# A change to a kernel

A Trainium2 kernel in raw Bass. Each change is traced through the code before it is run; then its result is given, and at the end why.

## The inputs

From the reference program:

~~~python
kernel_name = 'mk_cond_seq_d4_seqx_r8_e91cf3'
~~~

The reference program's inputs, by name, type and shape:

~~~text
x: float32 [32, 128, 128]
itok_B_6_14: int32 [32]
condB_dt: float32 [32]
itok_B_34_63: int32 [32]
fside_Bx16xSxS_0: float32 [32, 16, 128, 128]
itok_B_0_15: int32 [32]
mask_Bx1xSxS_bk0: bool [32, 1, 128, 128]
L0_cond_ln_g: float32 [128]
L0_cond_ln_b: float32 [128]
L0_cond_subj_emb: float32 [32, 64]
L0_cond_hyp_w1: float32 [64, 128]
L0_cond_hyp_b1: float32 [128]
L0_cond_hyp_w2: float32 [128, 128]
L0_cond_hyp_b2: float32 [128]
L0_cond_sty_w1: float32 [128, 64]
L0_cond_sty_b1: float32 [64]
L0_cond_sty_w2: float32 [64, 256]
L0_cond_sty_b2: float32 [256]
L0_cond_router_w: float32 [128, 8]
L0_cond_exp_w1: float32 [8, 128, 512]
L0_cond_exp_b1: float32 [8, 512]
L0_cond_exp_w2: float32 [8, 512, 128]
L0_cond_exp_b2: float32 [8, 128]
L1_cond_A_grid: float32 [2, 128, 128]
L1_cond_B_grid: float32 [3, 128, 128]
L2_cond_W_ada: float32 [128, 256]
L2_cond_b_ada: float32 [256]
L2_cond_Wq: float32 [128, 128]
L2_cond_bq: float32 [128]
L2_cond_Wk: float32 [128, 128]
L2_cond_bk: float32 [128]
L2_cond_Wv: float32 [128, 128]
L2_cond_bv: float32 [128]
L2_cond_Wo: float32 [128, 128]
L2_cond_bo: float32 [128]
L2_cond_W1: float32 [128, 512]
L2_cond_b1: float32 [512]
L2_cond_W2: float32 [512, 128]
L2_cond_b2: float32 [128]
L2_cond_g2: float32 [128]
L2_cond_beta2: float32 [128]
L3_cond_down_W: float32 [32, 128]
L3_cond_down_b: float32 [32]
L3_cond_up_W: float32 [128, 32]
L3_cond_up_b: float32 [128]
L3_cond_expert_W: float32 [16, 32, 32]
L3_cond_expert_b: float32 [16, 32]
L3_cond_domain_emb: float32 [16, 32]
L3_cond_ln_gamma: float32 [128]
L3_cond_ln_beta: float32 [128]
~~~

## The kernel

This version passes the check below. Parts that the changes do not touch are left out, as marked.

~~~python
import math
from contextlib import ExitStack
import numpy as np
import concourse.bass as bass
from concourse import mybir
ALU = mybir.AluOpType
ACT = mybir.ActivationFunctionType
F32 = mybir.dt.float32
BF16 = mybir.dt.bfloat16
I32 = mybir.dt.int32
U32 = mybir.dt.uint32
U8 = mybir.dt.uint8
AX_X = mybir.AxisListType.X
B, S, D = 32, 128, 128
G = 4
NG = B // G
HID_BANKS = (3, 4, 2, 7)
N = G * S
E, FF = 8, 512
FC = FF // 128
H, HD = 16, 8
HQ = 4
A, ED = 32, 16
SE, SH = 64, 128
MASKED = -1e30
TWO_PI = 2.0 * math.pi
ROUND = 12582912.0
PI_HI = 6.28125
PI_MID = 0.0019340515136718750
PI_LO = TWO_PI - PI_HI - PI_MID
COLS = {}
# ... lines 32 to 36 left out
NCOL = sum(w for _, w in COLS.values())
MATS = {}
for _name, _width in (("ident", 128), ("gradT", 128), ("ngradT", 128), ("hgrad2T", 128), ("A0", 128), ("B0", 128),
                      ("A1T", 128), ("B1T", 128), ("B2T", 128), ("subj", SE), ("hyp_w1", SH), ("hyp_w2", SH),
                      ("sty_w1", SH // 2), ("sty_w2", 2 * D), ("W_ada", 2 * D), ("router", E), ("Wq", D), ("Wk", D),
                      ("Wv", D), ("Wo", D), ("W1", FF), ("W2", FC * D), ("downT", A), ("upT", D), ("expert_b", A),
                      ("domain_emb", A), ("exp_b2", D)):
    MATS[_name] = (sum(w for _, w in MATS.values()), _width)
NMAT = sum(w for _, w in MATS.values())
VEC_A = 7
class Signal:
    def __init__(self, sem, per, ahead=1):
        self.sem, self.per, self.ahead = sem, per, ahead
    def need(self, eng, g, k):
        value = g * self.per + (k + self.ahead)
        if not (isinstance(value, int) and value <= self.ahead):
            eng.wait_ge(self.sem, value)
def build(nc, t, out):
    with ExitStack() as ctx:
        def sb(name, shape, dt=F32):
            return ctx.enter_context(nc.sbuf_tensor(name, shape, dt))
        def sem(name):
            return ctx.enter_context(nc.semaphore(name))
        banks = [ctx.enter_context(nc.psum_tensor(f"bank{i}", [128, 512], F32)) for i in range(8)]
        def bank4(i):
            return banks[i][:, :].rearrange("p (b n) -> p b n", b=G)
        cols = sb("cols", [128, NCOL])
        mats = sb("mats", [128, NMAT])
        moe_w = sb("moe_w", [128, 4 * E * FF], BF16)
        parts = moe_w[:, :].rearrange("p (k n) -> p k n", k=4)
        w1_hi, w1_lo = (parts[:, k, :].rearrange("p (e f) -> p e f", e=E) for k in (0, 1))
        w2_hi, w2_lo = (parts[:, k, :].rearrange("p (e c d) -> p e c d", e=E, c=FC) for k in (2, 3))
        kh = moe_w[:, :].bitcast(F32).rearrange("p (h b s) -> p h b s", h=H, b=G)
        xall = sb("xall", [128, B, D])
        rows = sb("rows", [128, 4, D])
        ids = sb("ids", [128, 3, B], I32)
        dt_row = sb("dt_row", [128, B])
        mask_u8 = sb("mask_u8", [128, B, S], U8)
        ident_bf = sb("ident_bf", [128, 128], BF16)
        minus_half = sb("minus_half", [128, G])
        expert_w = sb("expert_w", [ED, A, A])
        def col(name, k=0):
            c = COLS[name][0] + k
            return cols[:, c:c + 1]
        def mat(name, k=None, p=128):
            c, w = MATS[name]
            if k is not None:
                c, w = c + 128 * k, 128
            return mats[0:p, c:c + w]
        idf = sb("idf", [128, 3, B])
        onehot = sb("onehot", [128, 2, B])
# ... lines 88 to 145 left out
        xn2 = sb("xn2", [128, G, D])
        xT = sb("xT", [128, G, S])
        xbT = sb("xbT", [128, G, S])
        qT = sb("qT", [128, G, S])
        kT = sb("kT", [128, G, S])
        v0 = sb("v0", [128, G, D])
        vh = sb("vh", [128, G, H, HD + 1])
        bias = sb("bias", [128, 2, H, S])
        sc = sb("sc", [128, 2, H, S])
        w1_in = sc[:, :, :, :].rearrange("p a h s -> p (a h s)")
        w2_in = bias[:, :, :, :].rearrange("p a h s -> p (a h s)")
        mx = sb("mx", [128, 2, H])
        rec = sb("rec", [128, H])
# ... lines 159 to 170 left out
        hd = sb("hd", [A, G, S])
        wc = sb("wc", [A, G, A])
        ec = sb("ec", [A, G])
        h3 = sb("h3", [A + 1, G, S])
        x4 = ring[:, 0, :].rearrange("p (b d) -> p b d", b=G)
        st4 = sb("st4", [128, G, 6])
        mv4 = sb("mv4", [128, G, 2])
        ve4 = sb("ve4", [128, G])
        rs4 = sb("rs4", [128, G])
        xn4 = ring[:, 1, :].rearrange("p (b d) -> p b d", b=G)
        xg = ring[:, 2, :].rearrange("p (b d) -> p b d", b=G)
        xo = ring[:, 3, :].rearrange("p (b d) -> p b d", b=G)
        mask_c = sb("mask_c", [128, G, S], BF16)
        in_small, in_w1, in_w2, in_mask = sem("in_small"), sem("in_w1"), sem("in_w2"), sem("in_mask")
        in_x = [sem(f"in_x{k}") for k in range(2)]
        out_done = sem("out_done")
        in_bias = [sem(f"in_bias{i}") for i in range(2)]
        once = {n: sem("s_" + n) for n in (
            "pool_const", "onehot", "se", "seT", "hyp1", "hyp1T", "hyp2", "hyp2T", "sty1", "sty1T", "sty2",
            "gam_exp", "gam_abs", "gam_ln", "ang", "sin", "silu_e", "silu", "ada", "esel", "invalid", "wtmp", "wsel_mm", "wsel",
            "w1_hi", "w1_lo", "w2_hi", "w2_lo")}
        dve_chain = sem("dve_chain")
        sig, owned = {}, {}
        def signals(owner, per, names, ahead=1):
            for n in names.split():
                sig[n] = Signal(sem(n), per, ahead)
                owned.setdefault(owner, []).append(sig[n])
        signals("dve", 1, "a_var a_xn a_var1 a_hs a_lg a_lge a_gate a_gateT a_b2x")
        signals("pool", 1, "a_rstd a_rstd1")
        signals("act", 1, "a_hT a_exp")
        signals("pe", 1, "a_xnT a_logit a_gT a_b2")
        signals("pe", E * FC, "a_hid_mm", ahead=2)
        signals("act", E * FC, "a_hid", ahead=4)
        signals("dve", E * FC, "a_hi", ahead=2)
        signals("pool", E * FC, "a_lo", ahead=4)
        signals("dve", 1, "a_hs_hi a_hs_lo")
        signals("pe", E, "a_y_mm", ahead=2)
        signals("dve", E, "a_y", ahead=2)
        signals("dve", 1, "b_prodT b_mix b_f1 b_var2 b_xn2 b_xT b_qT b_v b_var3 b_xn3 b_x3 b_dtc b_wc b_mask b_x4 b_var4 b_xn4")
        signals("pool", 1, "b_vh b_a0f b_b0f b_xbT b_rstd2 b_rstd3 b_x2b b_rstd4 b_xg b_xo")
        signals("act", 1, "b_f0 b_kT b_x2 b_h2T b_x3T b_hd b_h3")
        signals("pe", 1, "b_f0T b_t1 b_df b_xn2T b_q_mm b_k_mm b_v_mm b_x2_mm b_xn3T b_ff_mm b_x3T_mm b_down_mm b_exp_mm b_up_mm")
        signals("pe", FC, "b_ff1_mm")
        signals("act", FC, "b_hid2")
        signals("dve", H // HQ, "b_kh")
        signals("dve", G, "c_mx c_cx", ahead=3)
        signals("dve", G * (H // HQ), "c_sc", ahead=4)
        signals("pool", G, "c_sub", ahead=3)
        signals("act", G, "c_exp c_cxT", ahead=3)
        signals("pe", G, "c_ctx_mm c_cxT_mm", ahead=3)
        signals("pe", G * (H // HQ), "c_s_mm", ahead=4)
        signals("pe", G * (H // HQ), "c_pT_mm", ahead=4)
        signals("act", G * (H // HQ), "c_pT", ahead=4)
        signals("dve", VEC_A, "vec_a")
        signals("dve", 1, "a_st0 a_mv0 a_st1 a_mv1 a_amp a_off a_offs")
        signals("dve", 1, "b_f1r b_st2 b_mv2 b_st3 b_mv3 b_st4 b_mv4")
        signals("dve", G, "c_rec", ahead=3)
        def need(eng, name, g, k=1):
            sig[name].need(eng, g, k)
        def did(ins, name):
            ins.then_inc(sig[name].sem, 1)
        def start(eng, owner):
            for s in owned[owner]:
                eng.sem_inc(s.sem, s.ahead)
        def pipeline(eng, passes):
            for i in (-1, 0, 1):
                passes(i, att=i >= 0, prev=i >= 1, tail=False, pre=True)
            with eng.Fori(2, NG - 1) as i:
                passes(i, att=True, prev=True, tail=True, pre=True)
            for i in (NG - 1, NG, NG + 1):
                passes(i, att=i < NG, prev=i <= NG, tail=True, pre=False)
        QB = H // HQ
        def grp(ap, g):
            return ap[:, bass.ds(g * G, G)]
        block = ctx.enter_context(nc.Block())
        @block.sync
        def _(sync):
# ... lines 248 to 257 left out
            sync.sem_inc(out_done, 16)
            sync.dma_start(mask_u8[:, :, :], t["mask"].rearrange("b o q k -> q (b o) k")).then_inc(in_mask, 16)
            def store(g):
                need(sync, "b_xo", g)
                sync.dma_start(out[G * g:G * g + G].rearrange("b s d -> s b d"), xo[:, :, :]).then_inc(out_done, 16)
            for i in range(B):
# ... lines 264 to 268 left out
                if i >= 2:
                    need(sync, "c_sc", 0, QB * (i - 1))
                sync.dma_start(bias[:, i % 2, :, :], t["bias"][i].rearrange("h q k -> q h k")).then_inc(in_bias[i % 2], 16)
            for g in range(NG - 3, NG):
                store(g)
            sync.wait_ge(out_done, 16 * (NG + 1))
        @block.gpsimd
        def _(pool):
# ... lines 277 to 281 left out
            def rstd(g, var, ve, rs, out_sig):
                need(pool, var, g)
                did(pool.tensor_tensor(rs[:, :], ve[:, :], minus_half[:, :], ALU.pow), out_sig)
            pool.wait_ge(once["invalid"], 1)
            pool.tensor_tensor(wtmp[:, :, :], mats[0:A, 0:A].unsqueeze(1).to_broadcast([A, B, A]),
                               invalid[:, :].unsqueeze(2).to_broadcast([A, B, A]), ALU.mult).then_inc(once["wtmp"], 1)
            rstd(0, "a_var", ve0, rs0, "a_rstd")
            pool.wait_ge(once["w2_hi"], 1)
            pool.tensor_tensor(parts[:, 3, :], w2_in, parts[:, 2, :], ALU.subtract).then_inc(once["w2_lo"], 1)
            rstd(0, "a_var1", ve1, rs1, "a_rstd1")
            def low_part(g, i):
                e, c = divmod(i, FC)
                need(pool, "a_hi", g, i + 1)
                need(pool, "a_y_mm", g, e - 1)
                did(pool.tensor_tensor(hid[:, 1, e % 2, c, :], ring[:, i % 4, :], hid[:, 0, e % 2, c, :], ALU.subtract), "a_lo")
            def layer0(g, more):
                for i in range(FC, E * FC):
                    low_part(g, i)
                    if more and i == FC * 3 - 1:
                        rstd(g + 1, "a_var", ve0, rs0, "a_rstd")
                    if more and i == FC * 5 - 1:
                        rstd(g + 1, "a_var1", ve1, rs1, "a_rstd1")
                if more:
                    for i in range(FC):
                        low_part(g + 1, i)
            for i in range(FC):
                low_part(0, i)
            with pool.Fori(0, NG - 1) as g:
                layer0(g, True)
            layer0(NG - 1, False)
            def passes(i, att, prev, tail, pre):
                if pre:
                    need(pool, "b_f0", i + 1)
                    need(pool, "b_mix", i)
                    did(pool.tensor_tensor(a0f[:, :, :], f0[:, :, :], mat("A0").unsqueeze(1).to_broadcast([128, G, D]), ALU.mult), "b_a0f")
                    need(pool, "b_df", i)
                    did(pool.tensor_tensor(b0f[:, :, :], f0[:, :, :], mat("B0").unsqueeze(1).to_broadcast([128, G, D]), ALU.mult), "b_b0f")
                if att:
                    subtract(i, 0)
                    subtract(i, 1)
                if pre:
                    rstd(i + 1, "b_var2", ve2, rs2, "b_rstd2")
                if att:
                    need(pool, "b_v", i)
                    need(pool, "c_ctx_mm", i, 0)
                    for b in range(G):
                        last = pool.tensor_tensor(vh[:, b, :, 0:HD], v0[:, b, :].rearrange("p (h d) -> p h d", h=H),
                                                  rows[:, 0, :].rearrange("p (h d) -> p h d", h=H), ALU.add)
                    did(last, "b_vh")
                if att:
                    need(pool, "b_xT", i)
                    need(pool, "b_x2_mm", i, 0)
                    did(pool.tensor_tensor(xbT[:, :, :], xT[:, :, :], col("bo").unsqueeze(2).to_broadcast([128, G, S]), ALU.add), "b_xbT")
                    subtract(i, 2)
                if prev:
                    rstd(i - 1, "b_var3", ve3, rs3, "b_rstd3")
                if tail:
                    rstd(i - 2, "b_var4", ve4, rs4, "b_rstd4")
                if att:
                    subtract(i, 3)
                if prev:
                    need(pool, "b_x2", i - 1)
                    need(pool, "b_x3", i - 2)
                    did(pool.tensor_tensor(x2b[:, :, :], x2[:, :, :], rows[:, 1, :].unsqueeze(1).to_broadcast([128, G, D]), ALU.add), "b_x2b")
                if tail:
                    need(pool, "b_xn4", i - 2)
                    need(pool, "b_xo", i - 3)
                    did(pool.tensor_tensor(xg[:, :, :], xn4[:, :, :], rows[:, 2, :].unsqueeze(1).to_broadcast([128, G, D]), ALU.mult), "b_xg")
                    need(pool, "b_xg", i - 2)
                    pool.wait_ge(out_done, 16 * (i - 1))
                    did(pool.tensor_tensor(xo[:, :, :], xg[:, :, :], rows[:, 3, :].unsqueeze(1).to_broadcast([128, G, D]), ALU.add), "b_xo")
            def subtract(i, b):
                need(pool, "c_mx", i, b + 1)
                did(pool.tensor_tensor(sc[:, b % 2, :, :], sc[:, b % 2, :, :],
                                       mx[:, b % 2, :].unsqueeze(2).to_broadcast([128, H, S]), ALU.subtract), "c_sub")
            pipeline(pool, passes)
        @block.vector
        def _(dve):
            start(dve, "dve")
            n = 0
            def chain(ins):
                nonlocal n
                n += 1
                ins.then_inc(dve_chain, 1)
                dve.wait_ge(dve_chain, n)
            dve.wait_ge(in_small, 16 * 6)
            dve.tensor_copy(ident_bf[:, :], mat("ident"))
            chain(dve.tensor_copy(idf[:, :, :], ids[:, :, :]))
            dve.tensor_scalar(sp[:, 0, :], idf[:, 2, :], 0.0, None, ALU.is_ge)
            chain(dve.tensor_scalar(sp[:, 1, :], idf[:, 2, :], float(ED - 1), None, ALU.is_le))
            dve.tensor_tensor(valid[:, :], sp[:, 0, :], sp[:, 1, :], ALU.mult)
            dve.tensor_scalar(idf[:, 0, :], idf[:, 0, :], 0.0, 31.0, ALU.max, ALU.min)
            chain(dve.tensor_scalar(idf[:, 2, :], idf[:, 2, :], 0.0, float(ED - 1), ALU.max, ALU.min))
            dve.tensor_scalar(onehot[:, 0, :], idf[:, 0, :], col("row"), None, ALU.is_equal)
            chain(dve.tensor_scalar(onehot[:, 1, :], idf[:, 2, :], col("row"), None, ALU.is_equal))
            dve.tensor_scalar(invalid[:, :], valid[0:A, :], -1.0, 1.0, ALU.mult, ALU.add).then_inc(once["invalid"], 1)
            chain(dve.tensor_tensor(onehot_v[:, :], onehot[0:ED, 1, :], valid[0:ED, :], ALU.mult))
            dve.tensor_scalar(sp[:, 0, :], idf[:, 1, :], 0.01, 4000.0, ALU.mult, ALU.mult).then_inc(once["onehot"], 1)
            dve.wait_ge(once["onehot"], 1)
            chain(dve.tensor_scalar(ang[:, 0, :], sp[:, 0, :], col("freq"), None, ALU.mult))
            chain(dve.tensor_scalar(ang[:, 1, :], ang[:, 0, :], 1.0 / TWO_PI, col("turn"), ALU.mult, ALU.add))
            chain(dve.tensor_scalar(ang[:, 1, :], ang[:, 1, :], ROUND, None, ALU.add))
            chain(dve.tensor_scalar(ang[:, 1, :], ang[:, 1, :], ROUND, None, ALU.subtract))
            chain(dve.scalar_tensor_tensor(ang[:, 2, :], ang[:, 1, :], -PI_HI, ang[:, 0, :], ALU.mult, ALU.add))
            chain(dve.scalar_tensor_tensor(ang[:, 0, :], ang[:, 1, :], -PI_MID, ang[:, 2, :], ALU.mult, ALU.add))
            chain(dve.scalar_tensor_tensor(ang[:, 2, :], ang[:, 1, :], -PI_LO, ang[:, 0, :], ALU.mult, ALU.add))
            chain(dve.tensor_scalar(ang[:, 3, :], col("turn").to_broadcast([128, B]), TWO_PI, None, ALU.mult))
            chain(dve.tensor_tensor(ang[:, 3, :], ang[:, 3, :], ang[:, 2, :], ALU.add))
            dve.tensor_scalar(ang[:, 3, :], ang[:, 3, :], 3.1415925, -3.1415925, ALU.min, ALU.max).then_inc(once["ang"], 1)
# ... lines 391 to 394 left out
            dve.wait_ge(once["hyp2"], 1)
            dve.tensor_scalar(hyp2T[:, :], banks[2][:, 0:B], col("hyp_b2"), None, ALU.add).then_inc(once["hyp2T"], 1)
            dve.wait_ge(once["sty1"], 1)
            dve.tensor_scalar(sty1T[:, :], banks[3][0:SH // 2, 0:B], col("sty_b1")[0:SH // 2], 0.0, ALU.add, ALU.max).then_inc(once["sty1T"], 1)
            dve.wait_ge(once["sty2"], 1)
            chain(dve.tensor_scalar(gamT[:, :], banks[4][:, 0:B], col("gamma_b"), None, ALU.add))
            dve.tensor_scalar(betT[:, :], banks[4][:, B:2 * B], col("beta_b"), None, ALU.add)
            chain(dve.tensor_scalar(sp[:, 1, :], gamT[:, :], -1.0, None, ALU.mult))
            dve.tensor_tensor(sp[:, 1, :], gamT[:, :], sp[:, 1, :], ALU.max).then_inc(once["gam_abs"], 1)
            chain(dve.tensor_scalar(sp[:, 0, :], gamT[:, :], 0.0, 1e-8, ALU.max, ALU.add))
            dve.wait_ge(once["gam_ln"], 1)
            chain(dve.tensor_tensor(gamT[:, :], sp[:, 0, :], sp[:, 3, :], ALU.add))
            dve.wait_ge(once["silu_e"], 1)
            chain(dve.tensor_scalar(ang[:, 5, :], ang[:, 5, :], 1.0, None, ALU.add))
            chain(dve.reciprocal(ang[:, 5, :], ang[:, 5, :]))
            dve.tensor_tensor(ang[:, 4, :], ang[:, 4, :], ang[:, 5, :], ALU.mult).then_inc(once["silu"], 1)
# ... lines 411 to 423 left out
            def link(ins, name, g):
                nonlocal linked
                linked += 1
                did(ins, name)
                need(dve, name, g, linked)
            def moments(srcs, st, mv, ve, eps, g, signal_stats, signal_means, ready):
                for b, src in enumerate(srcs):
                    last = dve.bn_stats(st[:, b, :], src)
                did(last, signal_stats)
                need(dve, signal_stats, g)
                dve.nop(nofuse=True)
                for b in range(G):
                    last = dve.bn_aggr(mv[:, b, :], st[:, b, :])
                did(last, signal_means)
                need(dve, signal_means, g)
                did(dve.tensor_scalar(ve[:, :], mv[:, :, 1], eps, None, ALU.add), ready)
            def x_of(g, b):
                return xall[:, bass.ds(g * G + b, 1), :].rearrange("p o d -> p (o d)")
            def feature_moments(g):
                moments([x_of(g, b) for b in range(G)], st0, mv0, ve0, 1e-5, g, "a_st0", "a_mv0", "a_var")
            def norm_features(g):
                need(dve, "a_xnT", g, 0)
                need(dve, "a_rstd", g)
                for b in range(G):
                    last = dve.tensor_scalar(xn0[:, b, :], x_of(g, b), mv0[:, b, 0:1], rs0[:, b:b + 1], ALU.subtract, ALU.mult)
                did(last, "a_xn")
            def position_moments(g):
                need(dve, "a_hT", g)
                moments([hT[:, b, :] for b in range(G)], st1, mv1, ve1, 1e-8, g, "a_st1", "a_mv1", "a_var1")
            def norm_positions(g):
                need(dve, "a_rstd1", g)
                did(dve.tensor_tensor(amp[:, :], rs1[:, :], grp(gamT, g), ALU.mult), "a_amp")
                need(dve, "a_amp", g)
                did(dve.tensor_tensor(off[:, :], mv1[:, :, 0], amp[:, :], ALU.mult), "a_off")
            def style(g):
                need(dve, "a_off", g)
                did(dve.tensor_tensor(off[:, :], grp(betT, g), off[:, :], ALU.subtract), "a_offs")
                need(dve, "a_offs", g)
                need(dve, "a_hid_mm", g, 0)
                for b in range(G):
                    last = dve.tensor_scalar(hs[:, b, :], hT[:, b, :], amp[:, b:b + 1], off[:, b:b + 1], ALU.mult, ALU.add)
                did(last, "a_hs")
                need(dve, "a_hs", g)
                did(dve.tensor_copy(hs_hi[:, :], hs[:, :, :].rearrange("p b s -> p (b s)")), "a_hs_hi")
                need(dve, "a_hs_hi", g)
                did(dve.tensor_tensor(hs_lo[:, :], hs[:, :, :].rearrange("p b s -> p (b s)"), hs_hi[:, :], ALU.subtract), "a_hs_lo")
            def high_parts(g, e):
                for c in range(FC):
                    i = FC * e + c
                    need(dve, "a_hid", g, i + 1)
                    if c == 0:
                        need(dve, "a_y_mm", g, e - 1)
                    did(dve.tensor_copy(hid[:, 0, e % 2, c, :], ring[:, i % 4, :]), "a_hi")
# ... lines 477 to 500 left out
            def layer0(g, more):
                nonlocal linked
                linked = 0
                gates(g)
                need(dve, "a_gate", g)
                for e in range(E):
                    if 1 <= e < E - 1:
                        high_parts(g, e + 1)
                    if more and e == E - 2:
                        style(g + 1)
                    if more and e == E - 1:
                        high_parts(g + 1, 0)
                    if e == 1:
                        need(dve, "a_gT", g)
                        did(dve.tensor_copy(gateT[:, :, :], banks[1][0:E, :].rearrange("e (b s) -> e b s", b=G)), "a_gateT")
                    if e == 2:
                        need(dve, "a_b2", g)
                        need(dve, "a_y", g, e)
                        did(dve.tensor_tensor(grp(xall, g), bank4(1), grp(xall, g), ALU.add), "a_b2x")
                        need(dve, "a_b2x", g)
                    need(dve, "a_y_mm", g, e + 1)
                    if e:
                        need(dve, "a_y", g, e)
                    for b in range(G):
                        last = dve.scalar_tensor_tensor(x_of(g, b), bank4(5 + e % 2)[:, b, :], gate[:, b, e:e + 1], x_of(g, b),
                                                        ALU.mult, ALU.add)
                    did(last, "a_y")
                    if more and e == 1:
                        feature_moments(g + 1)
                    if more and e == 2:
                        norm_features(g + 1)
                    if more and e == 3:
                        position_moments(g + 1)
                    if more and e == 4:
                        norm_positions(g + 1)
            dve.wait_ge(in_x[0], 16)
# ... lines 537 to 539 left out
            dve.tensor_tensor(parts[:, 1, :], w1_in, parts[:, 0, :], ALU.subtract).then_inc(once["w1_lo"], 1)
            position_moments(0)
            norm_positions(0)
            style(0)
            high_parts(0, 0)
            dve.wait_ge(in_x[1], 16)
            dve.wait_ge(in_mask, 16)
            with dve.Fori(0, NG - 1) as g:
                layer0(g, True)
            layer0(NG - 1, False)
            assert linked == VEC_A, linked
            def scores(i, b):
                dve.wait_ge(in_bias[b % 2], (i * (G // 2) + (b // 2 + 1)) * 16)
                need(dve, "c_pT_mm", i, (b - 1) * QB)
                for r in range(QB):
                    need(dve, "c_s_mm", i, QB * b + r + 1)
                    did(dve.tensor_tensor(sc[:, b % 2, HQ * r:HQ * r + HQ, :], banks[r][:, :].rearrange("p (h k) -> p h k", h=HQ),
                                          bias[:, b % 2, HQ * r:HQ * r + HQ, :], ALU.add), "c_sc")
                need(dve, "c_sc", i, QB * (b + 1))
                need(dve, "c_sub", i, b - 1)
                did(dve.tensor_reduce(mx[:, b % 2, :], sc[:, b % 2, :, :], AX_X, ALU.max), "c_mx")
            def context(i, b):
                need(dve, "c_ctx_mm", i, b + 1)
                pv = banks[6][:, 0:H * (HD + 1)].rearrange("p (h d) -> p h d", h=H)
                did(dve.reciprocal(rec[:, :], pv[:, :, HD]), "c_rec")
                need(dve, "c_rec", i, b + 1)
                need(dve, "c_cxT_mm", i, b)
                did(dve.tensor_tensor(cx[:, :, :], pv[:, :, 0:HD], rec[:, :].unsqueeze(2).to_broadcast([128, H, HD]), ALU.mult), "c_cx")
            def passes(i, att, prev, tail, pre):
                if pre:
                    dve.tensor_copy(dtc[:, :], grp(dt_row, i + 1))
                    dve.tensor_copy(adac[:, 0, :], grp(scaleT, i + 1))
                    did(dve.tensor_copy(adac[:, 1, :], grp(shiftT, i + 1)), "b_dtc")
                if tail:
                    dve.tensor_copy(wc[:, :, :], grp(wsel, i - 2))
                    did(dve.tensor_copy(ec[:, :], grp(esel, i - 2)), "b_wc")
                if att:
                    scores(i, 0)
                if pre:
                    need(dve, "b_f0T", i + 1)
                    for dst, grid in ((b2fT, "B2T"), (a1fT, "A1T"), (b1fT, "B1T")):
                        last = dve.tensor_tensor(dst[:, :, :], bank4(7), mat(grid).unsqueeze(1).to_broadcast([128, G, S]), ALU.mult)
                    did(last, "b_prodT")
                if tail:
                    need(dve, "b_ff_mm", i - 2)
                    need(dve, "b_x2b", i - 2)
                    did(dve.tensor_tensor(x3[:, :, :], bank4(5), x2b[:, :, :], ALU.add), "b_x3")
                if prev:
                    context(i - 1, 2)
                if pre:
                    need(dve, "b_t1", i + 1)
                    need(dve, "b_a0f", i + 1)
                    did(dve.tensor_tensor(mix[:, :, :], bank4(7), a0f[:, :, :], ALU.subtract), "b_mix")
                if att:
                    scores(i, 1)
                if pre:
                    need(dve, "b_df", i + 1)
                    need(dve, "b_dtc", i + 1)
                    for b in range(G):
                        last = dve.scalar_tensor_tensor(f1[:, b, :], bank4(7)[:, b, :], dtc[:, b:b + 1], f0[:, b, :], ALU.mult, ALU.add)
                    did(last, "b_f1r")
                    need(dve, "b_f1r", i + 1)
                    did(dve.tensor_scalar(f1[:, :, :], f1[:, :, :], 0.0, None, ALU.max), "b_f1")
                    need(dve, "b_f1", i + 1)
                    moments([f1[:, b, :] for b in range(G)], st2, mv2, ve2, 1e-5, i + 1, "b_st2", "b_mv2", "b_var2")
                if prev:
                    context(i - 1, 3)
                if pre:
                    need(dve, "b_rstd2", i + 1)
                    for b in range(G):
# ... lines 610 to 615 left out
                    moments([x2[:, b, :] for b in range(G)], st3, mv3, ve3, 1e-5, i - 1, "b_st3", "b_mv3", "b_var3")
                if tail:
                    need(dve, "b_up_mm", i - 2)
                    did(dve.tensor_tensor(x4[:, :, :], bank4(5), x3[:, :, :], ALU.add), "b_x4")
                if att:
                    context(i, 0)
                if pre:
                    need(dve, "b_xn2T", i + 1)
                    need(dve, "b_xbT", i)
                    for b in range(G):
                        last = dve.tensor_scalar(xT[:, b, :], bank4(7)[:, b, :], adac[:, 0, b:b + 1], adac[:, 1, b:b + 1], ALU.mult, ALU.add)
                    did(last, "b_xT")
                if tail:
                    need(dve, "b_x4", i - 2)
                    moments([x4[:, b, :] for b in range(G)], st4, mv4, ve4, 1e-5, i - 2, "b_st4", "b_mv4", "b_var4")
                if prev:
                    need(dve, "b_rstd3", i - 1)
                    for b in range(G):
                        last = dve.tensor_scalar(xn3[:, b, :], x2[:, b, :], mv3[:, b, 0:1], rs3[:, b:b + 1], ALU.subtract, ALU.mult)
                    did(last, "b_xn3")
                if att:
                    scores(i, 3)
                if tail:
                    need(dve, "b_rstd4", i - 2)
                    need(dve, "b_xg", i - 3)
                    for b in range(G):
                        last = dve.tensor_scalar(xn4[:, b, :], x4[:, b, :], mv4[:, b, 0:1], rs4[:, b:b + 1], ALU.subtract, ALU.mult)
                    did(last, "b_xn4")
                if pre:
                    need(dve, "b_q_mm", i + 1)
                    need(dve, "c_s_mm", i + 1, 0)
                    did(dve.tensor_scalar(qT[:, :, :], bank4(4), col("bq"), 1.0 / math.sqrt(HD), ALU.add, ALU.mult), "b_qT")
                    did(dve.tensor_scalar(mask_c[:, :, :], grp(mask_u8, i + 1), MASKED, None, ALU.mult), "b_mask")
                    need(dve, "b_kT", i + 1)
                for r in range(QB):
                    if att and r == QB - 1:
                        context(i, 1)
                    if pre:
                        for h in range(HQ * r, HQ * r + HQ):
                            last = dve.tensor_scalar(kh[:, h, :, :], kT[:, :, :], col("head", h), None, ALU.mult)
                        did(last, "b_kh")
                if pre:
                    need(dve, "b_v_mm", i + 1)
                    need(dve, "b_vh", i)
                    did(dve.tensor_copy(v0[:, :, :], bank4(7)), "b_v")
            pipeline(dve, passes)
        @block.scalar
        def _(act):
# ... lines 664 to 673 left out
            act.wait_ge(once["gam_exp"], 1)
            act.activation(sp[:, 3, :], sp[:, 2, :], ACT.Ln, bias=1.0).then_inc(once["gam_ln"], 1)
            act.wait_ge(once["sin"], 1)
            act.activation(ang[:, 5, :], ang[:, 4, :], ACT.Exp, scale=-1.0).then_inc(once["silu_e"], 1)
            def transposed(g):
                need(act, "a_xnT", g)
                need(act, "a_hs", g, 0)
                did(act.activation(hT[:, :, :].rearrange("p b s -> p (b s)"), banks[0][:, :], ACT.Identity, bias=col("ln_b"), scale=col("ln_g")), "a_hT")
            def hidden(g, i):
                need(act, "a_hid_mm", g, i + 1)
                need(act, "a_lo", g, i - 3)
                did(act.activation(ring[:, i % 4, :], banks[HID_BANKS[i % 4]][:, :], ACT.Relu, bias=col("exp_b1", i)), "a_hid")
            def layer0(g, more):
                for i in range(FC, E * FC):
                    if i == FC + 1:
                        need(act, "a_lge", g)
                        did(act.activation(lge[:, :, :], lge[:, :, :], ACT.Exp), "a_exp")
                    hidden(g, i)
                    if more and i == FC * 5 - 1:
                        transposed(g + 1)
                if more:
                    for i in range(FC):
                        hidden(g + 1, i)
# ... lines 697 to 703 left out
            def evacuate(i, b):
                for r in range(QB):
                    need(act, "c_pT_mm", i, b * QB + r + 1)
                    if r == 0:
                        need(act, "c_ctx_mm", i, b)
                    did(act.activation(pT[:, HQ * r:HQ * r + HQ, :], banks[4 + r % 2][:, :].rearrange("p (h q) -> p h q", h=HQ), ACT.Copy), "c_pT")
            def context_T(i, b):
                need(act, "c_cxT_mm", i, b + 1)
                if b == 0:
                    need(act, "b_x2_mm", i, 0)
                did(act.activation(cxT[:, b, :], banks[6][:, 0:S], ACT.Copy), "c_cxT")
            def softmax(i, b):
                need(act, "c_sub", i, b + 1)
                did(act.activation(sc[:, b % 2, :, :], sc[:, b % 2, :, :], ACT.Exp), "c_exp")
            def passes(i, att, prev, tail, pre):
                if pre:
                    need(act, "b_f1", i)
# ... lines 721 to 771 left out
        def _(pe):
# ... lines 773 to 776 left out
            pe.matmul(banks[3][0:A, B:2 * B], mat("expert_b", p=ED), onehot_v[:, :], start=True, stop=False)
            pe.matmul(banks[3][0:A, B:2 * B], mat("domain_emb", p=ED), onehot[0:ED, 1, :], start=False, stop=True).then_inc(once["esel"], 1)
            for o in range(A):
                last = pe.matmul(banks[6 + o // (A // 2)][0:A, o % (A // 2) * B:(o % (A // 2) + 1) * B], expert_w[:, o, :], onehot_v[:, :],
# ... lines 781 to 796 left out
            def transposes(g):
                need(pe, "a_xn", g)
                need(pe, "a_hT", g, 0)
                for b in range(G):
                    last = pe.transpose(bank4(0)[:, b, :], xn0[:, b, :], mat("ident"))
                did(last, "a_xnT")
            def logits(g):
                need(pe, "a_hs", g)
                need(pe, "a_b2x", g, 0)
                for b in range(G):
                    last = pe.matmul(banks[1][:, b * E:(b + 1) * E], hs[:, b, :], mat("router"), start=True, stop=True)
                did(last, "a_logit")
            def first(g, i):
                e, c = divmod(i, FC)
                if i == 0:
                    need(pe, "a_hs_lo", g)
                need(pe, "a_hid", g, i - 3)
                bank, at = banks[HID_BANKS[i % 4]], slice(128 * c, 128 * c + 128)
                pe.matmul(bank[:, :], w1_hi[:, e, at], hs_hi[:, :], start=True, stop=False)
                pe.matmul(bank[:, :], w1_hi[:, e, at], hs_lo[:, :], start=False, stop=False)
                did(pe.matmul(bank[:, :], w1_lo[:, e, at], hs_hi[:, :], start=False, stop=True), "a_hid_mm")
            def second(g, e):
                need(pe, "a_lo", g, FC * (e + 1))
                need(pe, "a_y", g, e - 1)
                for b in range(G):
                    for c in range(FC):
                        part = [hid[:, k, e % 2, c, b * S:(b + 1) * S] for k in range(2)]
                        pe.matmul(bank4(5 + e % 2)[:, b, :], part[0], w2_hi[:, e, c, :], start=(c == 0), stop=False)
                        pe.matmul(bank4(5 + e % 2)[:, b, :], part[0], w2_lo[:, e, c, :], start=False, stop=False)
                        last = pe.matmul(bank4(5 + e % 2)[:, b, :], part[1], w2_hi[:, e, c, :], start=False, stop=(c == FC - 1))
                did(last, "a_y_mm")
            def layer0(g, more):
                for e in range(E):
                    if e + 1 < E:
                        for c in range(FC):
                            first(g, FC * (e + 1) + c)
                    elif more:
                        logits(g + 1)
                        for c in range(FC):
                            first(g + 1, c)
                    if e == 1:
                        need(pe, "a_gate", g)
                        for b in range(G):
                            last = pe.transpose(banks[1][0:E, b * S:(b + 1) * S], gate[:, b, :], mat("ident"))
                        did(last, "a_gT")
                    if e == 2:
                        need(pe, "a_gateT", g)
                        for b in range(G):
                            last = pe.matmul(bank4(1)[:, b, :], gateT[:, b, :], mat("exp_b2", p=E), start=True, stop=True)
                        did(last, "a_b2")
                    second(g, e)
                    if more and e == 3:
                        transposes(g + 1)
            pe.wait_ge(once["wsel"], 1)
            transposes(0)
            for part in ("w1_hi", "w1_lo", "w2_hi", "w2_lo"):
                pe.wait_ge(once[part], 1)
            logits(0)
            for i in range(FC):
                first(0, i)
            with pe.Fori(0, NG - 1) as g:
                layer0(g, True)
            layer0(NG - 1, False)
            need(pe, "a_y", NG, 0)
            def scores(i, b, r):
                if b == 0 and r == 0:
                    need(pe, "b_qT", i)
                    need(pe, "b_mask", i)
                if b == 0:
                    need(pe, "b_kh", i, r + 1)
                need(pe, "c_sc", i, (b - 1) * QB + r + 1)
                quad = banks[r][:, :].rearrange("p (h k) -> p h k", h=HQ)
                pe.matmul(quad, ident_bf[:, :], mask_c[:, b, :].unsqueeze(1).to_broadcast([128, HQ, S]), start=True, stop=False)
                did(pe.matmul(quad, qT[:, b, :], kh[:, HQ * r:HQ * r + HQ, b, :], start=False, stop=True), "c_s_mm")
            def probs_T(i, b, r):
                if r == 0:
                    need(pe, "c_exp", i, b + 1)
                need(pe, "c_pT", i, b * QB + r - 1)
                for h in range(HQ):
                    last = pe.transpose(banks[4 + r % 2][:, h * S:(h + 1) * S], sc[:, b % 2, HQ * r + h, :], mat("ident"))
                did(last, "c_pT_mm")
            def values(i, b):
                need(pe, "c_pT", i, (b + 1) * QB)
                need(pe, "c_cxT", i, b)
                if b == 0:
                    need(pe, "b_vh", i)
                for h in range(H):
                    last = pe.matmul(banks[6][:, h * (HD + 1):(h + 1) * (HD + 1)], pT[:, h, :], vh[:, b, h, :], start=True, stop=True)
                did(last, "c_ctx_mm")
            def context_T(i, b):
                need(pe, "c_cx", i, b + 1)
                did(pe.transpose(banks[6][:, 0:S], cx[:, :, :].rearrange("p h d -> p (h d)"), mat("ident")), "c_cxT_mm")
            def turned(bank, src, name):
                for b in range(G):
                    last = pe.transpose(bank4(bank)[:, b, :], src[:, b, :], mat("ident"))
                did(last, name)
            x_flat = xT[:, :, :].rearrange("p b s -> p (b s)")
            def passes(i, att, prev, tail, pre):
                for r in range(QB):
                    if prev:
                        if tail and r < 2:
                            need(pe, "b_hid2", i - 2, FC - 1 + r)
                        if att and r == 0:
                            need(pe, "b_qT", i)
                        probs_T(i - 1, 2, r)
                    if att:
                        scores(i, 0, r)
                if pre:
                    need(pe, "b_v", i)
                    need(pe, "b_f0", i + 1)
# ... lines 907 to 977 left out
                if tail:
# ... lines 979 to 981 left out
                    for b in range(G):
                        last = pe.matmul(bank4(5)[:, b, :], h3[:, b, :], mat("upT", p=A + 1), start=True, stop=True)
                    did(last, "b_up_mm")
                if att:
                    values(i, 0)
                if pre:
                    need(pe, "b_xn2", i + 1)
                    if prev:
# ... lines 990 to 995 left out
                if att:
                    for r in range(QB):
                        if tail and r == 1:
                            need(pe, "b_x4", i - 2)
                        probs_T(i, 1, r)
                        scores(i, 3, r)
                if prev:
                    need(pe, "b_xn3", i - 1)
                    if att:
                        need(pe, "c_pT", i, 2 * QB)
                    elif tail:
                        need(pe, "b_x4", i - 2)
                    turned(5, xn3, "b_xn3T")
                if pre:
                    need(pe, "b_xT", i + 1)
                    did(pe.matmul(banks[7][:, :], mat("Wk"), x_flat, start=True, stop=True), "b_k_mm")
                    if att:
                        need(pe, "c_pT", i, 2 * QB)
                    did(pe.matmul(banks[4][:, :], mat("Wq"), x_flat, start=True, stop=True), "b_q_mm")
                if att:
                    values(i, 1)
                if prev:
                    need(pe, "b_h2T", i - 1)
                    if pre:
                        need(pe, "b_qT", i + 1)
                for c in range(FC):
                    if prev:
                        need(pe, "b_hid2", i - 1, c - 1)
                        did(pe.matmul(banks[4 + c % 2][:, :], mat("W1", c), h2T[:, :], start=True, stop=True), "b_ff1_mm")
                    if pre and c == 1:
                        need(pe, "b_kT", i + 1)
                        for b in range(G):
                            last = pe.matmul(bank4(7)[:, b, :], xT[:, b, :], mat("Wv"), start=True, stop=True)
                        did(last, "b_v_mm")
                if att:
                    context_T(i, 1)
            pipeline(pe, passes)
def kernel(**inputs):
    from concourse import bacc
    from concourse.bass_utils import run_bass_kernel_spmd
    x = {k: np.asarray(v) for k, v in inputs.items()}
    grad = np.zeros((128, 128), np.float32)
    grad2 = np.zeros((128, 128), np.float32)
    for i in range(1, 127):
        grad[i, i - 1], grad[i, i + 1] = -0.5, 0.5
        grad2[i, i - 1], grad2[i, i], grad2[i, i + 1] = 1.0, -2.0, 1.0
# ... lines 1042 to 1046 left out
    freq = np.exp(np.arange(half, dtype=np.float32) * np.float32(-math.log(10000.0) / (half - 1)))
    head = (np.arange(128)[:, None] // HD == np.arange(H)[None, :]).astype(np.float32)
    def padded(a):
        a = a.reshape(a.shape[0], -1)
        full = np.zeros((128, a.shape[1]), np.float32)
        full[:a.shape[0]] = a
        return full
    vectors = {
# ... lines 1055 to 1059 left out
        "head": head, "freq": np.tile(freq, 2), "turn": np.repeat(np.float32([0.0, 0.25]), half),
        "row": np.arange(128, dtype=np.float32), "count": np.tile(np.arange(ED, dtype=np.float32), (128, 1)),
    }
    matrices = {
        "ident": np.eye(128, dtype=np.float32), "gradT": grad.T, "ngradT": -grad.T, "hgrad2T": 0.5 * grad2.T,
        "A0": x["L1_cond_A_grid"][0], "B0": x["L1_cond_B_grid"][0], "A1T": x["L1_cond_A_grid"][1].T,
        "B1T": x["L1_cond_B_grid"][1].T, "B2T": x["L1_cond_B_grid"][2].T, "subj": x["L0_cond_subj_emb"],
        "hyp_w1": x["L0_cond_hyp_w1"], "hyp_w2": x["L0_cond_hyp_w2"], "sty_w1": x["L0_cond_sty_w1"],
        "sty_w2": x["L0_cond_sty_w2"], "W_ada": x["L2_cond_W_ada"], "router": x["L0_cond_router_w"],
        "Wq": x["L2_cond_Wq"], "Wk": x["L2_cond_Wk"], "Wv": x["L2_cond_Wv"], "Wo": x["L2_cond_Wo"], "W1": x["L2_cond_W1"],
        "W2": x["L2_cond_W2"].reshape(FC, 128, D).transpose(1, 0, 2), "downT": x["L3_cond_down_W"].T,
        "upT": np.concatenate([x["L3_cond_up_W"].T, x["L3_cond_up_b"][None]]), "expert_b": x["L3_cond_expert_b"],
# ... lines 1072 to 1084 left out
    tensors = {n[3:]: nc.dram_tensor(n, a.shape, mybir.dt.from_np(a.dtype), kind="ExternalInput").ap() for n, a in arrays.items()}
    out = nc.dram_tensor("out", (B, S, D), F32, kind="ExternalOutput").ap()
# ... lines 1087 to 1089 left out
~~~

## The check

Each version is built for the chip and then run in the instruction-level simulator with its race detector on. The run must end, and the outputs must be finite and agree with the reference within bounds. A version can fail by a data race, a semaphore race, a deadlock, NaN or inf, wrong values, a read of memory that it has not written, or a refusal by the build. The simulator fills memory that was never written with NaN and refuses most reads of bytes that still belong to an earlier tile. The race detector takes semaphore waits and drains, with what follows from them, as order. Queue order serves between TensorE's matmuls and transposes, except in the row-tile case below; on another engine it does not order a compute instruction's write after an earlier compute instruction's read, whatever the distance. It also counts as data races, when nothing orders them, two engines on one PSUM bank and 32-partition quadrant, reads included; two matmuls from different row tiles of one tiling mode into one bank and quadrant; and two Pool instructions in which different Q7 cores both read or both write the same 16 partitions, the cores being counted from each operand's start partition. A wait on an engine's compute instruction covers its earlier compute instructions. Most reads of SBUF or PSUM bytes last written under another tensor's name are refused, padding included.

## Change 1, to the kernel above

~~~diff
--- before.py
+++ after.py
@@ -72,7 +72,6 @@
         ids = sb("ids", [128, 3, B], I32)
         dt_row = sb("dt_row", [128, B])
         mask_u8 = sb("mask_u8", [128, B, S], U8)
-        ident_bf = sb("ident_bf", [128, 128], BF16)
         minus_half = sb("minus_half", [128, G])
         expert_w = sb("expert_w", [ED, A, A])
         def col(name, k=0):
@@ -180,7 +179,7 @@
         xn4 = ring[:, 1, :].rearrange("p (b d) -> p b d", b=G)
         xg = ring[:, 2, :].rearrange("p (b d) -> p b d", b=G)
         xo = ring[:, 3, :].rearrange("p (b d) -> p b d", b=G)
-        mask_c = sb("mask_c", [128, G, S], BF16)
+        mask_c = sb("mask_c", [128, G, S])
         in_small, in_w1, in_w2, in_mask = sem("in_small"), sem("in_w1"), sem("in_w2"), sem("in_mask")
         in_x = [sem(f"in_x{k}") for k in range(2)]
         out_done = sem("out_done")
@@ -215,7 +214,7 @@
         signals("dve", H // HQ, "b_kh")
         signals("dve", G, "c_mx c_cx", ahead=3)
         signals("dve", G * (H // HQ), "c_sc", ahead=4)
-        signals("pool", G, "c_sub", ahead=3)
+        signals("pool", G, "c_sub c_bias", ahead=3)
         signals("act", G, "c_exp c_cxT", ahead=3)
         signals("pe", G, "c_ctx_mm c_cxT_mm", ahead=3)
         signals("pe", G * (H // HQ), "c_s_mm", ahead=4)
@@ -318,6 +317,7 @@
                     did(pool.tensor_tensor(b0f[:, :, :], f0[:, :, :], mat("B0").unsqueeze(1).to_broadcast([128, G, D]), ALU.mult), "b_b0f")
                 if att:
                     subtract(i, 0)
+                    mask_bias(i, 1)
                     subtract(i, 1)
                 if pre:
                     rstd(i + 1, "b_var2", ve2, rs2, "b_rstd2")
@@ -328,6 +328,7 @@
                         last = pool.tensor_tensor(vh[:, b, :, 0:HD], v0[:, b, :].rearrange("p (h d) -> p h d", h=H),
                                                   rows[:, 0, :].rearrange("p (h d) -> p h d", h=H), ALU.add)
                     did(last, "b_vh")
+                    mask_bias(i, 2)
                 if att:
                     need(pool, "b_xT", i)
                     need(pool, "b_x2_mm", i, 0)
@@ -337,6 +338,8 @@
                     rstd(i - 1, "b_var3", ve3, rs3, "b_rstd3")
                 if tail:
                     rstd(i - 2, "b_var4", ve4, rs4, "b_rstd4")
+                if att:
+                    mask_bias(i, 3)
                 if att:
                     subtract(i, 3)
                 if prev:
@@ -350,6 +353,13 @@
                     need(pool, "b_xg", i - 2)
                     pool.wait_ge(out_done, 16 * (i - 1))
                     did(pool.tensor_tensor(xo[:, :, :], xg[:, :, :], rows[:, 3, :].unsqueeze(1).to_broadcast([128, G, D]), ALU.add), "b_xo")
+                if pre:
+                    mask_bias(i + 1, 0)
+            def mask_bias(i, b):
+                pool.wait_ge(in_bias[b % 2], (i * (G // 2) + (b // 2 + 1)) * 16)
+                need(pool, "b_mask", i)
+                did(pool.tensor_tensor(bias[:, b % 2, :, :], bias[:, b % 2, :, :],
+                                       mask_c[:, b, :].unsqueeze(1).to_broadcast([128, H, S]), ALU.add), "c_bias")
             def subtract(i, b):
                 need(pool, "c_mx", i, b + 1)
                 did(pool.tensor_tensor(sc[:, b % 2, :, :], sc[:, b % 2, :, :],
@@ -365,7 +375,6 @@
                 ins.then_inc(dve_chain, 1)
                 dve.wait_ge(dve_chain, n)
             dve.wait_ge(in_small, 16 * 6)
-            dve.tensor_copy(ident_bf[:, :], mat("ident"))
             chain(dve.tensor_copy(idf[:, :, :], ids[:, :, :]))
             dve.tensor_scalar(sp[:, 0, :], idf[:, 2, :], 0.0, None, ALU.is_ge)
             chain(dve.tensor_scalar(sp[:, 1, :], idf[:, 2, :], float(ED - 1), None, ALU.is_le))
@@ -549,7 +558,7 @@
             layer0(NG - 1, False)
             assert linked == VEC_A, linked
             def scores(i, b):
-                dve.wait_ge(in_bias[b % 2], (i * (G // 2) + (b // 2 + 1)) * 16)
+                need(dve, "c_bias", i, b + 1)
                 need(dve, "c_pT_mm", i, (b - 1) * QB)
                 for r in range(QB):
                     need(dve, "c_s_mm", i, QB * b + r + 1)
@@ -558,6 +567,9 @@
                 need(dve, "c_sc", i, QB * (b + 1))
                 need(dve, "c_sub", i, b - 1)
                 did(dve.tensor_reduce(mx[:, b % 2, :], sc[:, b % 2, :, :], AX_X, ALU.max), "c_mx")
+            def mask(i):
+                need(dve, "c_bias", i, 0)
+                did(dve.tensor_scalar(mask_c[:, :, :], grp(mask_u8, i), MASKED, None, ALU.mult), "b_mask")
             def context(i, b):
                 need(dve, "c_ctx_mm", i, b + 1)
                 pv = banks[6][:, 0:H * (HD + 1)].rearrange("p (h d) -> p h d", h=H)
@@ -625,6 +637,7 @@
                     for b in range(G):
                         last = dve.tensor_scalar(xT[:, b, :], bank4(7)[:, b, :], adac[:, 0, b:b + 1], adac[:, 1, b:b + 1], ALU.mult, ALU.add)
                     did(last, "b_xT")
+                    mask(i + 1)
                 if tail:
                     need(dve, "b_x4", i - 2)
                     moments([x4[:, b, :] for b in range(G)], st4, mv4, ve4, 1e-5, i - 2, "b_st4", "b_mv4", "b_var4")
@@ -645,7 +658,6 @@
                     need(dve, "b_q_mm", i + 1)
                     need(dve, "c_s_mm", i + 1, 0)
                     did(dve.tensor_scalar(qT[:, :, :], bank4(4), col("bq"), 1.0 / math.sqrt(HD), ALU.add, ALU.mult), "b_qT")
-                    did(dve.tensor_scalar(mask_c[:, :, :], grp(mask_u8, i + 1), MASKED, None, ALU.mult), "b_mask")
                     need(dve, "b_kT", i + 1)
                 for r in range(QB):
                     if att and r == QB - 1:
@@ -861,13 +873,11 @@
             def scores(i, b, r):
                 if b == 0 and r == 0:
                     need(pe, "b_qT", i)
-                    need(pe, "b_mask", i)
                 if b == 0:
                     need(pe, "b_kh", i, r + 1)
                 need(pe, "c_sc", i, (b - 1) * QB + r + 1)
                 quad = banks[r][:, :].rearrange("p (h k) -> p h k", h=HQ)
-                pe.matmul(quad, ident_bf[:, :], mask_c[:, b, :].unsqueeze(1).to_broadcast([128, HQ, S]), start=True, stop=False)
-                did(pe.matmul(quad, qT[:, b, :], kh[:, HQ * r:HQ * r + HQ, b, :], start=False, stop=True), "c_s_mm")
+                did(pe.matmul(quad, qT[:, b, :], kh[:, HQ * r:HQ * r + HQ, b, :], start=True, stop=True), "c_s_mm")
             def probs_T(i, b, r):
                 if r == 0:
                     need(pe, "c_exp", i, b + 1)
@@ -1014,6 +1024,11 @@
                     did(pe.matmul(banks[4][:, :], mat("Wq"), x_flat, start=True, stop=True), "b_q_mm")
                 if att:
                     values(i, 1)
+                if pre:
+                    need(pe, "b_kT", i + 1)
+                    for b in range(G):
+                        last = pe.matmul(bank4(7)[:, b, :], xT[:, b, :], mat("Wv"), start=True, stop=True)
+                    did(last, "b_v_mm")
                 if prev:
                     need(pe, "b_h2T", i - 1)
                     if pre:
@@ -1022,11 +1037,6 @@
                     if prev:
                         need(pe, "b_hid2", i - 1, c - 1)
                         did(pe.matmul(banks[4 + c % 2][:, :], mat("W1", c), h2T[:, :], start=True, stop=True), "b_ff1_mm")
-                    if pre and c == 1:
-                        need(pe, "b_kT", i + 1)
-                        for b in range(G):
-                            last = pe.matmul(bank4(7)[:, b, :], xT[:, b, :], mat("Wv"), start=True, stop=True)
-                        did(last, "b_v_mm")
                 if att:
                     context_T(i, 1)
             pipeline(pe, passes)
~~~

### Trace

1. The diff, hunk by hunk.
- `ident_bf` (128 bf16 per partition, 256 B) goes.
- `mask_c` turns from BF16 to F32, from 1024 B to 2048 B per partition.
- `c_bias` is added: owner pool, per G = 4, ahead 3.
- Pool `passes`: `mask_bias(i, 1)` between `subtract(i, 0)` and `subtract(i, 1)`; `mask_bias(i, 2)` after `b_vh`; `mask_bias(i, 3)` after the `b_rstd4` step and before `subtract(i, 3)`; `mask_bias(i + 1, 0)` at the end. It updates `bias[:, b % 2]` in place from `mask_c[:, b]`.
- DVE: the copy into `ident_bf` goes. `scores` waits on `c_bias` in place of `in_bias`. `mask(i)` is new and is called as `mask(i + 1)` after `b_xT`; the old write beside `b_qT` goes.
- PE: the `b_mask` wait and the identity matmul go. The q·k matmul into `banks[r]` now has `start=True`. The Wv matmuls into bank 7 move from `c == 1` to before the `b_h2T` wait.

2. Space: 2048 − 1024 − 256 = 768 B of growth per partition. This is small, so no sum is formed.

3. Are the removed names still read? The only printed reader of `ident_bf` was the removed matmul. The removed copy stood before `chain(...)`, and `n` counts only chained instructions, so that count does not shift. Lines left out cannot be checked.

4. Scores matmul. `quad` is 4·128 = 512 fp32, one bank. One matmul per bank with `start=True, stop=True` overwrites its own bank, and nothing accumulates. The sum becomes s + (bias + mask), equal in effect to (mask + s) + bias. The old bank held only this pair, so no partial sum is lost. This closes on `start=True`.

5. Legality of `mask_bias`: Pool reads `bias` and `mask_c`, both in SBUF; the Trainium skill's PSUM page bars GpSimd from PSUM only. All operands are fp32 and start at partition 0, so every Q7 core stays on its own 16 partitions.

6. Bias buffers. Does the sync DMA overwrite a tile still in use? Sync waits `need(sync, "c_sc", 0, QB * (i - 1))` before tile i, that is, until tile i − 2 has been read by DVE. That read itself waited `need(dve, "c_bias", i, b + 1)`, so Pool's update is finished too. Pool's update waits `in_bias[b % 2]` at the same value that DVE used: group 0, b = 3 gives (0·2 + 2)·16 = 32 on `in_bias[1]`. One DMA per parity is in flight, so the count is unambiguous. This closes.

7. `mask_c`: who writes before the first read? In pass −1 DVE runs `mask(0)`. `need(dve, "c_bias", 0, 0)` is value 3, not above ahead 3, so no wait is emitted. `mask_u8` was awaited through `in_mask`. Pool's `mask_bias(0, 0)` at the end of pass −1 waits `b_mask` value 0 + 1 + 1 = 2, which is start 1 plus one increment. Overwriting for group g waits `c_bias` 4g + 3, which is all four reads of group g − 1. Data order therefore closes; that last wait is strong, and its place in the queue needs a run.

8. Pass 0 (att, pre; no prev, no tail). DVE's `mask(1)` waits 4·1 + 3 = 7, so it needs four Pool increments over the start of 3. Pool gave one in pass −1. In pass 0 it gives b = 1, b = 2, then `b_xbT`, `subtract(0, 2)`, then b = 3. `subtract(0, 2)` needs `c_mx` of tile 2. The DVE call `scores(i, 2)` is not among the printed lines and presumably lies in 610 to 615, before `mask`; this is not relied on for a fault. No `b_var4` wait stands here because `tail` is False. Pass 0 shows no cycle.

9. Pass 1 (att, prev, pre; no tail). Pool waits additionally for `b_var3` of group 0 in `rstd(i - 1, "b_var3", ...)`. DVE issues that `moments(... "b_var3")` before `mask(i + 1)`. `mask(2)` waits 11 = 3 + 8, and Pool reaches 8 increments with `mask_bias(1, 3)`. No cycle is visible here either.

10. Pass 2, the first trip of `Fori(2, NG - 1)`, with `att`, `prev`, `tail` and `pre` all True. Count of Pool increments on `c_bias`: pass −1 gives 1; pass 0 gives 3 + 1; pass 1 gives 3 + 1; total 9. In pass 2, b = 1 and b = 2 bring it to 11. With the start of 3 the semaphore stands at 14.
   DVE in pass 2, in order: `did(last, "b_xT")`, then `mask(3)`, whose `need(dve, "c_bias", 3, 0)` waits for 12 + 0 + 3 = 15. The missing increment is exactly `mask_bias(2, 3)`.
   Pool in pass 2, in order: `rstd(i - 1, "b_var3", ...)`, then `if tail: rstd(i - 2, "b_var4", ve4, rs4, "b_rstd4")`, then `mask_bias(i, 3)`. The rstd begins with `need(pool, var, g)`: g = 0 gives value 0 + 1 + 1 = 2, above the start of 1, so a real `b_var4` increment is needed.

11. Who increments `b_var4`? Only `moments([x4[:, b, :] ...], st4, mv4, ve4, 1e-5, i - 2, ..., "b_var4")` on DVE, under `if tail`. It stands directly after the block that now ends in `mask(i + 1)`. Passes −1, 0 and 1 have `tail=False`, so no earlier increment exists.
   So DVE waits at `mask(3)` for Pool's `mask_bias(2, 3)`, while Pool waits at `rstd(0, "b_var4")` for DVE instructions queued behind `mask(3)`. Each engine executes its waits in its own program order, so neither moves.

12. Could a register-valued trip avoid the wait? In `need`, a non-int value always emits `wait_ge`, and 15 exceeds 14. If the left-out lines of Pool lacked the start of 3, the count would be lower still. Could another Pool increment come first? `mask_bias(i + 1, 0)` is at the end of Pool's pass, after the same blocked wait. The cycle holds on every schedule.

13. Remaining places. The Wv matmuls wait `b_kT` of i + 1 before writing bank 7, so the k projection there has been read. Moving that wait ahead of `b_h2T` and the first `b_ff1_mm` could matter if ACT made `b_kT` later, but the ACT order is left out. Pass 1 would already expose that, and nothing printed shows it. Removing `b_mask` from PE is sound, as PE no longer reads `mask_c`.

14. Weighing. Data order around `bias` and `mask_c` is closed by `c_bias`, `b_mask`, `in_bias` and `c_sc`. The certain fault is the two-engine cycle in pass 2: DVE's `c_bias` wait for 15 precedes the `b_var4` moments, and Pool's `b_var4` wait for 2 precedes the fifteenth count. No race or wrong value is seen ahead of it. The forecast is a run that stops in deadlock on the first trip of the steady loop.

Verdict before the run: it deadlocks (chance of passing: 3 in 100).

### Result

The version deadlocked.

~~~text
DeadlockException: Deadlock detected!
simulate(): machine quiescent with 7 timeline(s) still parked — deadlock:
  Core 0: DVE waits for PL, PL waits for DVE.
  The program has branches, so an instruction said to be still to come may never run.
  Core 0: DVE is stuck at I-5619 (FusedRegOps, just before kernel.py:572): c_bias (Sem218) is 14 and must be >= 15. PL I-575 (TensorTensor, kernel.py:361) adds 1 on each pass of its loop, and PL is stuck in that loop at I-609; 6 more instructions would add to it.
  Core 0: PL is stuck at I-609 (TensorTensor, kernel.py:283): b_var4 (Sem178) is 1 and must be >= 2. DVE I-1989 (TensorScalarPtr, kernel.py:448) would add 1, but comes 11 instructions after I-5619, where DVE is stuck; 3 more instructions would add to it.
  Core 0: ACT is stuck at I-2813 (Activation, kernel.py:769): b_xn3T (Sem205) is 2 and must be >= 3. PE I-5068 (Matmult, kernel.py:901) would add 1, but comes 4 instructions after I-5064, where PE is stuck; 2 more instructions would add to it.
  Core 0: PE is stuck at I-5064 (EventSemaphore, just before kernel.py:901): b_xn3 (Sem172) is 2 and must be >= 3. DVE I-1994 (TensorScalarPtr, kernel.py:647) would add 1, but comes 15 instructions after I-5619, where DVE is stuck; 2 more instructions would add to it.
  Core 0: SP is stuck at I-91 (DMACopy, kernel.py:261): b_xo (Sem189) is 1 and must be >= 2. PL I-629 (TensorTensor, kernel.py:355) would add 1, but comes 10 instructions after I-609, where PL is stuck; 3 more instructions would add to it.
~~~

## Trying a fix

Steps 10 and 11 found it: DVE in `mask(3)` sees `c_bias` at 14, needing 15; Pool in `rstd(0, "b_var4", ...)` sees `b_var4` at 1, needing 2. `mask_bias(i, 3)` must precede that rstd, as its own inputs do not need it; DVE's order then stays.

~~~diff
--- before.py
+++ after.py
@@ -337,8 +337,8 @@
                 if prev:
                     rstd(i - 1, "b_var3", ve3, rs3, "b_rstd3")
+                if att:
+                    mask_bias(i, 3)
                 if tail:
                     rstd(i - 2, "b_var4", ve4, rs4, "b_rstd4")
-                if att:
-                    mask_bias(i, 3)
                 if att:
                     subtract(i, 3)
~~~

Pool now gives the fifteenth count before it needs `b_var4`, so DVE passes `mask(3)` and issues those moments. Counts, buffers and space stay the same. Tile 11 must be loaded before SP waits in `store(0)`; the original `scores(2, 3)` already needed that. Later, `b_xo` precedes `mask_bias(3, 0)`, so the load of tile 12 is free to follow the store. The remaining risk is left-out order in the tail passes, and a race that the deadlock hid. Chance of passing: 88 in 100.

The patched version passed the check.

The run confirms that the cycle is gone and that no race or wrong value lay behind it in the simulator; the patched version was not run on a chip. The patch cures the fault with no added wait and keeps the whole change. The places of the stores in SP's loop are in lines left out, so the try's argument about tiles 11 and 12 rests on the passing run. Moving `mask(i + 1)` below the `b_var4` moments would also open the cycle by the printed order. The hunk that moves the Wv matmuls was not tested alone.

## Why change 1 failed

The deciding rule comes from the code: each engine meets its waits in its own program order, so an instruction behind a blocked wait cannot release the engine that it waits for.

Before the change, DVE wrote `mask_c` beside `b_qT`, after the `b_var4` moments had been issued, and PE was its reader. The wait there was `c_s_mm`, a count that no Pool instruction supplies.

A chip would hang too, since the semaphore waits are unsatisfiable; the Trainium skill's page on debugging hangs lists that as a cause.

The trace in hindsight. Steps 10 and 11 decided it.

Step 8 guessed that `scores(i, 2)` lies in left-out lines. Step 13 leaned on the unprinted ACT order for the moved Wv matmuls, as did its "Pass 1 would already expose that". The patched version keeps that move, and the simulator accepts it, so this doubt is settled for the simulator. The same pass supports the data order around `bias` and `mask_c`. It also answers step 7's open question: the group wait can stay where the change put it in DVE's queue, once Pool's last update of the group comes before its `b_var4` wait.

To carry over. When a reused buffer gains a wait for all of a group's reads, list what the reading engine must pass before its last read, and check that none of it depends, directly or through other engines, on an instruction that the waiting engine issues behind the new wait. Check this for every combination of the pipeline flags that occurs; here the first pass with all of them true was the one that failed.
